# Startup ordering of the Vector engine against the Pool-written constants in a hand-synchronised GNN decay, residual and layer-norm kernel

A Trainium2 kernel in raw Bass, reviewed for correctness before it was run.

## The reference

~~~python
import numpy as np
import jax
import jax.numpy as jnp
def _softmax(x, axis=-1):
    return jax.nn.softmax(x, axis=axis)
def _gelu(x):
    return jax.nn.gelu(x, approximate=True)
def _silu(x):
    return jax.nn.silu(x)
def _sigmoid(x):
    return jax.nn.sigmoid(x)
def _layernorm(x, axis=-1, eps=1e-05):
    m = jnp.mean(x, axis=axis, keepdims=True)
    v = jnp.var(x, axis=axis, keepdims=True)
    return (x - m) / jnp.sqrt(v + eps)
def _scatter_add(tgt, idx, src, axis=0):
    return tgt.at[idx].add(src)
def _segment_sum(src, seg, n):
    return jax.ops.segment_sum(src, seg, n)
kernel_name = 'mk_adj_resnorm_d1_adj_r2_58db30'
def setup_inputs(seed: int=0):
    np.random.seed(seed)
    _w = jnp.asarray
    def _rec_inputs():
        import jax
        import jax.numpy as jnp
        _gk = jax.random.key(seed)
        x = -9.806e-05 + 1 * jax.random.normal(jax.random.fold_in(_gk, 1), (4096, 64), jnp.float32)
        _w = (1.0 + jnp.arange(4096, dtype=jnp.float32)) ** (-0.5)
        _w = _w / _w.mean()
        _pij = jnp.clip(0.00390625 * _w[:, None] * _w[None, :], 0.0, 1.0)
        _a = jax.random.uniform(jax.random.fold_in(_gk, 2), (4096, 4096)) < _pij
        _af = _a.astype(jnp.float32)
        adj = _af
        return (x, adj)
    x, adj = _rec_inputs()
    def _L0_gnn_setup():
        import jax, jax.numpy as jnp
        import numpy as np
        N, D_IN, D_OUT = (4096, 64, 64)
        MAX_NEIGH = 100
        DECAY = 0.5
        key = jax.random.key(seed)
        k1, k2, k3, k4 = jax.random.split(key, 4)
        stdv = 1.0 / np.sqrt(D_OUT)
        inputs = {'input': jax.random.normal(k1, (N, D_IN), dtype=jnp.float32), 'adj': jax.random.randint(k2, (N, N), 0, 2).astype(jnp.float32), 'weight': jax.random.uniform(k3, (D_IN, D_OUT), minval=-stdv, maxval=stdv, dtype=jnp.float32), 'bias': jax.random.uniform(k4, (D_OUT,), minval=-stdv, maxval=stdv, dtype=jnp.float32)}
        return inputs
    _L0_gnn_all = _L0_gnn_setup()
    _L0_gnn_in = {k: v for k, v in _L0_gnn_all.items() if k in ('weight', 'bias')}
    del _L0_gnn_all
    return {'x': x, 'adj': adj, 'L0_gnn_weight': _L0_gnn_in['weight'], 'L0_gnn_bias': _L0_gnn_in['bias']}
def reference(x, adj, L0_gnn_weight, L0_gnn_bias):
    import jax
    import jax.numpy as jnp
    def _L0_gnn_ref(input, adj, weight, bias):
        import jax, jax.numpy as jnp
        import numpy as np
        N, D_IN, D_OUT = (4096, 64, 64)
        MAX_NEIGH = 100
        DECAY = 0.5
        support = input @ weight
        mask = (adj != 0).astype(support.dtype)
        rank = jnp.cumsum(mask, axis=1)
        deg = rank[:, -1:]
        k = jnp.minimum(deg, float(MAX_NEIGH))
        pos = rank - (deg - k)
        w = mask * jnp.where(pos > 0, DECAY ** (k - pos), 0.0)
        out = w @ support + bias
        return out
    x = _layernorm(x + _L0_gnn_ref(x, adj, L0_gnn_weight, L0_gnn_bias), axis=-1)
    return x
_drawn_inputs = setup_inputs
def setup_inputs(seed=0):
    import zlib
    import numpy as np
    out = dict(_drawn_inputs(seed))
    spreads = {}
    factors = {}
    for name, (base, spread) in spreads.items():
        noise = np.random.default_rng([zlib.crc32(name.encode()), seed]).standard_normal(out[name].shape)
        drawn = base * np.exp(spread * noise) if base else spread * noise
        out[name] = jnp.asarray(drawn.astype(out[name].dtype))
    for name, factor in factors.items():
        out[name] = (out[name] * factor).astype(out[name].dtype)
    return out
~~~

## The kernel before

This version failed with a data race:

~~~text
RaceCondition: Single-core race (core 0)
READ(adj_sb0) without proper synchronization with prior op WRITE(adj_sb0) which is Pool instruction #16, but this READ is only synchronized with Pool instructions through #4.
Prior Instruction I-232 :  PL Memset out=[dt.float32@adj_sb0_set+4096:[[4158, 128], [1, 62]]] mode=Const constant=0  update:S[consts]++1
Current Instruction I-1649 : DVE TensorScalarPtr out=[dt.bfloat16@marks0_set+2176:[[4224, 128], [128, 16], [1, 126]]] in=[dt.float32@adj_sb0_set+2142:[[4158, 128], [1, 2016]], 0, 1] op0=AluOpType.not_equal reverse0=False op1=AluOpType.add reverse1=False apply_transpose=False is_tensor_scalar_addr=False is_scalar_tensor_tensor=False is_tensor_tensor_scan=False negate_second_output=False  update:S[masked]++1
~~~

~~~python
import concourse.bass as bass
from concourse import mybir
from contextlib import ExitStack
def gnn_decay_resnorm_kernel(nc: bass.Bass, x: bass.AP, adj: bass.AP, weight: bass.AP, bias: bass.AP, out: bass.AP):
    fp32, bf16, i16 = mybir.dt.float32, mybir.dt.bfloat16, mybir.dt.int16
    ALU = mybir.AluOpType
    ACT = mybir.ActivationFunctionType
    AX = mybir.AxisListType
    P = 128
    N, D = x.shape
    MAX_NEIGH = 100
    EPS = 1e-5
    LSB = 128
    REAL, CARRY, ONES = P - 2, P - 2, P - 1
    NB = -(-N // REAL)
    PAD = NB * REAL
    TILES = N // P
    U = 4
    GROUPS = TILES // U
    CHUNK = [7, 7, 7, 6, 6]
    CH0 = [0, 7, 14, 21, 27]
    K = len(CHUNK)
    CW = max(CHUNK) * P
    TR_BANK = [0, 1, 2, 0, 1]
    BY_DVE = (1, 3)
    RING = 4
    LAG = 3
    ABOVE = -LSB
    TAG = 2 ** 14
    SELF = TAG - LSB
    SCALE = 2.0 ** (127 - MAX_NEIGH)
    ONE0 = LSB * (MAX_NEIGH + 1) - TAG - (ABOVE * (REAL - 1) + SELF + ABOVE)
    assert sum(CHUNK) == NB and ONE0 == -28 * LSB
    x_rows = x.rearrange("(t p) d -> p t d", p=P)
    out_rows = out.rearrange("(t p) d -> p t d", p=P)
    ctx = ExitStack()
    with ctx:
        def sb(name, shape, dt):
            return ctx.enter_context(nc.sbuf_tensor(name, shape, dt))
        def pb(name, shape, dt):
            return ctx.enter_context(nc.psum_tensor(name, shape, dt))
        def sem(name):
            return ctx.enter_context(nc.semaphore(name))
        adj_sb = [sb(f"adj_sb{u}", [P, PAD], fp32) for u in range(U)]
        marks = [sb(f"marks{u}", [P, NB, P], bf16) for u in range(U)]
        marksT = [sb(f"marksT{n}", [P, CW], bf16) for n in range(RING)]
        weights = [sb(f"weights{n}", [P, CW], i16) for n in range(RING)]
        h64 = sb("h64", [P, NB, 64], bf16)
        h32 = sb("h32", [P, NB, 32], bf16)
        h16 = sb("h16", [P, NB, 16], bf16)
        h8 = sb("h8", [P, NB, 8], bf16)
        block_sum = sb("block_sum", [P, NB], fp32)
        c128 = sb("c128", [P, NB - 1], fp32)
        x_sb = sb("x_sb", [P, TILES, D], fp32)
        xT = sb("xT", [D, PAD], fp32)
        w_sb = sb("w_sb", [D, D], fp32)
        bias_sb = sb("bias_sb", [P, D], fp32)
        xb = sb("xb", [P, TILES, D], fp32)
        support = sb("support", [P, NB, D], fp32)
        rest = sb("rest", [P, NB, D], fp32)
        parts = sb("parts", [P, NB, 3, D], bf16)
        ident_f = sb("ident_f", [P, P], fp32)
        ident = sb("ident", [P, P], bf16)
        rule_f = sb("rule_f", [P, P], fp32)
        rule = sb("rule", [P, P], bf16)
        z = sb("z", [P, U, D], fp32)
        zx = sb("zx", [P, U, D], fp32)
        stats = sb("stats", [P, U, 6], fp32)
        mv = sb("mv", [P, U, 2], fp32)
        veps = sb("veps", [P, U], fp32)
        rstd = sb("rstd", [P, U], fp32)
        mhalf = sb("mhalf", [P, U], fp32)
        eps = sb("eps", [P, U], fp32)
        zeros = sb("zeros", [P, NB], fp32)
        ones = sb("ones", [P, NB], fp32)
        y = sb("y", [P, 2, U, D], fp32)
        tr_ps = [pb(f"tr_ps{n}", [P, 1024], bf16) for n in range(3)]
        bits_ps = pb("bits_ps", [P, 2, 1024], fp32)
        sum_ps = pb("sum_ps", [P, 512], fp32)
        flat_ps = bits_ps[:, :, :].rearrange("p a b -> p (a b)")
        sums = [sum_ps[:, h * 3 * D:(h + 1) * 3 * D] for h in range(2)]
        adj_in = [sem(f"adj_in{u}") for u in range(U)]
        x_in, w_in, bias_in, out_done = sem("x_in"), sem("w_in"), sem("bias_in"), sem("out_done")
        pool_step = sem("pool_step")
        consts = sem("consts")
        support_T = sem("support_T")
        xT_done = sem("xT_done")
        support_out = sem("support_out")
        split = sem("split")
        reset = sem("reset")
        masked = sem("masked")
        halved = sem("halved")
        carried = sem("carried")
        transposed = sem("transposed")
        marksT_act, marksT_dve = sem("marksT_act"), sem("marksT_dve")
        counted = sem("counted")
        weighed = sem("weighed")
        multiplied = sem("multiplied")
        summed = sem("summed")
        added = sem("added")
        bn1, bn2 = sem("bn1"), sem("bn2")
        norm = sem("norm")
        HSTEPS, NSTEPS = 5, 4
        block = ctx.enter_context(nc.Block())
        def act_copies(k):
            return len([n for n in range(k) if n not in BY_DVE])
        def dve_copies(k):
            return k - act_copies(k)
        def wait_marksT(eng, g, u, k):
            t = g * U + u
            if k in BY_DVE:
                eng.wait_ge(marksT_dve, t * dve_copies(K) + dve_copies(k + 1))
            else:
                eng.wait_ge(marksT_act, t * act_copies(K) + act_copies(k + 1))
        def back(g, u, k, lag):
            s = u * K + k - lag
            return g + s // (U * K), s // K % U, s % K
        @block.sync
        def _(sp):
            def load(g, u, first):
                if not first:
                    sp.wait_ge(masked, 2 * ((g - 1) * U + u + 1))
                sp.dma_start(adj_sb[u][:, 0:N], adj[bass.ds((g * U + u) * P, P), :]).then_inc(adj_in[u], 16)
            def store(g, half):
                sp.wait_ge(norm, NSTEPS * (g + 1))
                sp.dma_start(out_rows[:, bass.ds(g * U, U), :], y[:, half]).then_inc(out_done, 16)
            sp.dma_start(x_sb[:], x_rows).then_inc(x_in, 16)
            sp.dma_start(w_sb[:], weight).then_inc(w_in, 16)
            sp.dma_start(bias_sb[:], bias.rearrange("(o d) -> o d", o=1).broadcast_to([P, D])).then_inc(bias_in, 16)
            for u in range(U):
                load(0, u, True)
            for u in range(U):
                load(1, u, False)
            with sp.Fori(1, GROUPS // 2) as h:
                for i in range(2):
                    for u in range(U):
                        load(h * 2 + i, u, False)
                    store(h * 2 + i - 2, i)
            for i in range(2):
                store(GROUPS - 2 + i, i)
            sp.wait_ge(out_done, 16 * GROUPS)
        @block.gpsimd
        def _(pool):
            gp = nc.gpsimd
            n_step = [0]
            def step(ins):
                n_step[0] += 1
                ins.then_inc(pool_step, 1)
            def wait_steps():
                pool.wait_ge(pool_step, n_step[0])
            step(gp.memset(ident_f[:], 0.0))
            step(gp.iota(rule_f[:], pattern=[[-LSB, P]], base=ONE0, channel_multiplier=0,
                         allow_small_or_imprecise_dtypes=True))
            step(gp.memset(xT[:, N:PAD], 0.0))
            wait_steps()
            step(gp.affine_select(out=ident_f[:], in_=ident_f[:], compare_op=ALU.not_equal, fill=1.0, base=0,
                                  pattern=[[-1, P]], channel_multiplier=1))
            step(gp.affine_select(out=rule_f[:], in_=rule_f[:], compare_op=ALU.is_ge, fill=float(ABOVE), base=-ONES,
                                  pattern=[[0, P]], channel_multiplier=1))
            wait_steps()
            step(gp.affine_select(out=rule_f[:], in_=rule_f[:], compare_op=ALU.is_gt, fill=0.0, base=0,
                                  pattern=[[-1, P]], channel_multiplier=1))
            step(gp.tensor_copy(ident[:], ident_f[:]))
            wait_steps()
            step(gp.affine_select(out=rule_f[:], in_=rule_f[:], compare_op=ALU.not_equal, fill=float(SELF), base=0,
                                  pattern=[[-1, P]], channel_multiplier=1))
            wait_steps()
            step(gp.memset(rule_f[:, REAL:P], 0.0))
            wait_steps()
            gp.tensor_copy(rule[:], rule_f[:]).then_inc(consts, 1)
            for u in range(U):
                gp.memset(adj_sb[u][:, N:PAD], 0.0).then_inc(consts, 1)
                gp.memset(marks[u][:, :, CARRY:P], 1.0).then_inc(consts, 1)
            gp.memset(c128[:], float(P)).then_inc(consts, 1)
            gp.memset(parts[:], 0.0).then_inc(consts, 1)
            step(gp.memset(mhalf[:], -0.5))
            step(gp.memset(eps[:], EPS))
            step(gp.memset(zeros[:], 0.0))
            step(gp.memset(ones[:], 1.0))
            pool.wait_ge(consts, 2 * U + 3)
            R = REAL
            pool.wait_ge(support_out, 2)
            gp.tensor_copy(parts[0:R, :, 0, :], support[0:R]).then_inc(split, 1)
            pool.wait_ge(split, 1)
            gp.tensor_tensor(rest[0:R], support[0:R], parts[0:R, :, 0, :], ALU.subtract).then_inc(split, 1)
            pool.wait_ge(split, 2)
            gp.tensor_copy(parts[0:R, :, 1, :], rest[0:R]).then_inc(split, 1)
            pool.wait_ge(split, 3)
            gp.tensor_tensor(rest[0:R], rest[0:R], parts[0:R, :, 1, :], ALU.subtract).then_inc(split, 1)
            pool.wait_ge(split, 4)
            gp.tensor_copy(parts[0:R, :, 2, :], rest[0:R]).then_inc(split, 1)
            pool.wait_ge(x_in, 16)
            pool.wait_ge(bias_in, 16)
            step(gp.tensor_tensor(xb[:], x_sb[:], bias_sb[:, None, :].broadcast_to([P, TILES, D]), ALU.add))
            wait_steps()
            def normalise(g, half, first):
                pool.wait_ge(summed, U * (g + 1))
                gp.tensor_tensor(zx[:], z[:], xb[:, bass.ds(g * U, U), :], ALU.add).then_inc(added, 1)
                pool.wait_ge(bn2, U * (g + 1))
                gp.tensor_tensor(veps[:], mv[:, :, 1], eps[:], ALU.add).then_inc(norm, 1)
                pool.wait_ge(norm, NSTEPS * g + 1)
                gp.tensor_tensor(rstd[:], veps[:], mhalf[:], ALU.pow).then_inc(norm, 1)
                if not first:
                    pool.wait_ge(out_done, 16 * (g - 1))
                gp.tensor_tensor(y[:, half], zx[:], mv[:, :, 0:1].broadcast_to([P, U, D]),
                                 ALU.subtract).then_inc(norm, 1)
                pool.wait_ge(norm, NSTEPS * g + 3)
                gp.tensor_tensor(y[:, half], y[:, half], rstd[:, :, None].broadcast_to([P, U, D]),
                                 ALU.mult).then_inc(norm, 1)
            def reset_carries(g):
                for u in range(U):
                    pool.wait_ge(transposed, K * (g * U + u + 1))
                    gp.tensor_tensor(marks[u][:, :, CARRY], zeros[:], ones[:], ALU.add).then_inc(reset, 1)
            reset_carries(0)
            normalise(0, 0, True)
            reset_carries(1)
            normalise(1, 1, True)
            with pool.Fori(1, GROUPS // 2) as h:
                for i in range(2):
                    reset_carries(h * 2 + i)
                    normalise(h * 2 + i, i, False)
        @block.tensor
        def _(pe):
            mm = nc.tensor.matmul
            pe.wait_ge(consts, 2 * U + 3)
            pe.wait_ge(x_in, 16)
            for h in range(2):
                if h:
                    pe.wait_ge(xT_done, h)
                for n in range(TILES // 2):
                    last = nc.tensor.transpose(flat_ps[0:D, n * P:(n + 1) * P], x_sb[:, h * TILES // 2 + n, :],
                                               ident_f[:])
                last.then_inc(support_T, 1)
            pe.wait_ge(w_in, 16)
            pe.wait_ge(xT_done, 2)
            for b in range(NB):
                dst = flat_ps[0:REAL, b * D:(b + 1) * D] if b < NB - 1 else sum_ps[0:REAL, 0:D]
                last = mm(dst, xT[:, b * REAL:(b + 1) * REAL], w_sb[:], start=True, stop=True)
            last.then_inc(support_T, 1)
            def transposes(g, u, k, first):
                if k == 0:
                    pe.wait_ge(carried, g * U + u + 1)
                before = [n for n in range(u * K + k) if TR_BANK[n % K] == TR_BANK[k]]
                if before:
                    wait_marksT(pe, g, before[-1] // K, before[-1] % K)
                elif not first:
                    wait_marksT(pe, g - 1, U - 1, max(n for n in range(K) if TR_BANK[n] == TR_BANK[k]))
                for n in range(CHUNK[k]):
                    last = nc.tensor.transpose(tr_ps[TR_BANK[k]][:, n * P:(n + 1) * P],
                                               marks[u][:, CH0[k] + n, :], ident[:])
                last.then_inc(transposed, 1)
            def count(g, u, k, first):
                s = u * K + k
                wait_marksT(pe, g, u, k)
                if s >= 2 or not first:
                    pe.wait_ge(weighed, g * (U * K) + s - 1)
                else:
                    pe.wait_ge(support_out, 2)
                for c in range(0, CHUNK[k] * P, 512):
                    e = min(c + 512, CHUNK[k] * P)
                    last = mm(bits_ps[:, s % 2, c:e], rule[:], marksT[s % RING][:, c:e], start=True, stop=True)
                last.then_inc(counted, 1)
            def product(g, u, k, first):
                s = u * K + k
                pe.wait_ge(weighed, g * (U * K) + s + 1)
                if k == 0:
                    if u >= 2 or not first:
                        pe.wait_ge(summed, g * U + u - 1)
                    elif u == 0:
                        pe.wait_ge(split, 5)
                w = weights[s % RING][:].bitcast(bf16)
                for n in range(CHUNK[k]):
                    b = CH0[k] + n
                    last = mm(sums[u % 2], w[:, n * P:(n + 1) * P], parts[:, b].rearrange("p a d -> p (a d)"),
                              start=(b == 0), stop=(b == NB - 1))
                last.then_inc(multiplied, 1)
            def group(g, first):
                for u in range(U):
                    for k in range(K):
                        s = u * K + k
                        transposes(g, u, k, first)
                        for fn, lag in ((count, 1), (product, LAG)):
                            if s >= lag or not first:
                                fn(*back(g, u, k, lag), first and s >= lag)
            group(0, True)
            with pe.Fori(1, GROUPS) as g:
                group(g, False)
            for d in range(LAG):
                if d < 1:
                    count(GROUPS - 1, U - 1, K - 1, False)
                product(*back(GROUPS - 1, U - 1, K - 1, LAG - 1 - d), False)
        @block.scalar
        def _(act):
            H = N // 2
            for h in range(2):
                act.wait_ge(support_T, h + 1)
                nc.scalar.copy(xT[:, h * H:(h + 1) * H], flat_ps[0:D, 0:H]).then_inc(xT_done, 1)
            act.wait_ge(support_T, 3)
            nc.scalar.mul(support[0:REAL, 0:NB - 1, :].rearrange("p b d -> p (b d)"),
                          flat_ps[0:REAL, 0:(NB - 1) * D], SCALE).then_inc(support_out, 1)
            nc.scalar.mul(support[0:REAL, NB - 1, :], sum_ps[0:REAL, 0:D], SCALE).then_inc(support_out, 1)
            def copy_marks(g, u, k, first):
                s = u * K + k
                act.wait_ge(transposed, g * (U * K) + s + 1)
                if s >= RING or not first:
                    act.wait_ge(counted, g * (U * K) + s + 1 - RING)
                c = CHUNK[k] * P
                nc.scalar.copy(marksT[s % RING][:, 0:c].bitcast(fp32),
                               tr_ps[TR_BANK[k]][:, 0:c].bitcast(fp32)).then_inc(marksT_act, 1)
            def weigh(g, u, k, first):
                s = u * K + k
                act.wait_ge(counted, g * (U * K) + s + 1)
                if s >= RING or not first:
                    act.wait_ge(multiplied, g * (U * K) + s + 1 - RING)
                c = CHUNK[k] * P
                nc.scalar.activation(weights[s % RING][:, 0:c], bits_ps[:, s % 2, 0:c],
                                     ACT.Relu).then_inc(weighed, 1)
            def group(g, first):
                for u in range(U):
                    for k in range(K):
                        if k not in BY_DVE:
                            copy_marks(g, u, k, first)
                        s = u * K + k
                        if s >= 1 or not first:
                            weigh(*back(g, u, k, 1), first and s >= 1)
            group(0, True)
            with act.Fori(1, GROUPS) as g:
                group(g, False)
            weigh(GROUPS - 1, U - 1, K - 1, False)
        @block.vector
        def _(dve):
            v = nc.vector
            HALF = NB // 2 + 1
            def mark(g, u, part, first):
                lo, hi = (0, HALF) if part == 0 else (HALF, NB)
                if part == 0:
                    dve.wait_ge(adj_in[u], 16 * (g + 1))
                    if not first:
                        dve.wait_ge(reset, (g - 1) * U + u + 1)
                v.tensor_scalar(marks[u][:, lo:hi, 0:REAL],
                                adj_sb[u][:, lo * REAL:hi * REAL].rearrange("p (b c) -> p b c", c=REAL),
                                0.0, 1.0, ALU.not_equal, ALU.add).then_inc(masked, 1)
            def block_sums(g, u, steps):
                t = g * U + u
                src = [marks[u], h64, h32, h16]
                dst = [h64, h32, h16, h8]
                for n in steps:
                    if n == 0:
                        dve.wait_ge(masked, 2 * t + 2)
                    else:
                        dve.wait_ge(halved, HSTEPS * t + n)
                    if n < 4:
                        w = 64 >> n
                        v.tensor_tensor(dst[n][:, :, :], src[n][:, :, 0:w], src[n][:, :, w:2 * w],
                                        ALU.add).then_inc(halved, 1)
                    elif n == 4:
                        v.tensor_reduce(block_sum[:], h8[:, :, :], AX.X, ALU.add).then_inc(halved, 1)
                    else:
                        v.tensor_tensor_scan(marks[u][:, NB - 2::-1, CARRY], block_sum[:, NB - 1:0:-1], c128[:],
                                             1.0, ALU.add, ALU.subtract).then_inc(carried, 1)
            def copy_marks(g, u, k, first):
                s = u * K + k
                dve.wait_ge(transposed, g * (U * K) + s + 1)
                if s >= RING or not first:
                    dve.wait_ge(counted, g * (U * K) + s + 1 - RING)
                c = CHUNK[k] * P
                v.tensor_copy(marksT[s % RING][:, 0:c].bitcast(fp32),
                              tr_ps[TR_BANK[k]][:, 0:c].bitcast(fp32)).then_inc(marksT_dve, 1)
            def add_parts(g, u, first):
                dve.wait_ge(multiplied, K * (g * U + u + 1))
                if u == 0 and not first:
                    dve.wait_ge(added, g)
                v.tensor_reduce(z[:, u, :], sums[u % 2].rearrange("p (a d) -> p d a", a=3), AX.X,
                                ALU.add).then_inc(summed, 1)
            def statistics(g, first):
                dve.wait_ge(added, g + 1)
                for u in range(U):
                    v.bn_stats(stats[:, u, :], zx[:, u, :]).then_inc(bn1, 1)
            def wait_statistics(g, first):
                dve.wait_ge(bn1, U * (g + 1))
                if not first:
                    dve.wait_ge(norm, NSTEPS * g)
            def aggregate():
                for u in range(U):
                    v.bn_aggr(mv[:, u, :], stats[:, u, :]).then_inc(bn2, 1)
            def tile(g, u, first):
                tile0 = first and u == 0
                if u == 3 and not first:
                    wait_statistics(g - 1, False)
                mark(g, u, 0, first)
                if u == 3 and not first:
                    aggregate()
                if not tile0:
                    g1, u1 = (g, u - 1) if u else (g - 1, U - 1)
                    copy_marks(g1, u1, 1, first)
                mark(g, u, 1, first)
                block_sums(g, u, (0,))
                if not tile0:
                    copy_marks(g1, u1, 3, first)
                block_sums(g, u, (1, 2, 3, 4, 5))
                if not (first and u < 2):
                    add_parts(*((g, u - 2, first) if u >= 2 else (g - 1, u + 2, False)))
                if u == 2 and not first:
                    statistics(g - 1, False)
            for u in range(U):
                tile(0, u, True)
            with dve.Fori(1, GROUPS) as g:
                for u in range(U):
                    tile(g, u, False)
            G = GROUPS - 1
            add_parts(G, U - 2, False)
            copy_marks(G, U - 1, 1, False)
            copy_marks(G, U - 1, 3, False)
            add_parts(G, U - 1, False)
            statistics(G, False)
            wait_statistics(G, False)
            aggregate()
_INS = ['x', 'adj', 'L0_gnn_weight', 'L0_gnn_bias']
_OUTS = [((4096, 64), 'float32')]
def kernel(**inputs):
    import numpy as _np
    import concourse.bacc as _bacc
    from concourse import mybir as _mybir
    from concourse.bass_utils import run_bass_kernel_spmd as _run
    nc = _bacc.Bacc("TRN2", target_bir_lowering=False, num_devices=1)
    arrays, args = {}, []
    for name in _INS:
        a = _np.ascontiguousarray(inputs[name])
        arrays[f"in_{name}_dram"] = a
        args.append(nc.dram_tensor(f"in_{name}_dram", a.shape, _mybir.dt.from_np(a.dtype), kind="ExternalInput").ap())
    for i, (shape, dtype) in enumerate(_OUTS):
        dt = _mybir.dt.from_np(_np.dtype(dtype))
        args.append(nc.dram_tensor(f"out_{i}_dram", shape, dt, kind="ExternalOutput").ap())
    gnn_decay_resnorm_kernel(nc, *args)
    r = _run(nc, [arrays], core_ids=[0])
    return r.results[0]["out_0_dram"]
~~~

## The change

The kernel turns each adjacency row into decay weights by building bf16 exponents with a rule matmul. It multiplies those weights by a three-way bf16 split of `x @ W`, adds the residual and bias, and normalises each row. All five engines run a software pipeline over 32 row tiles, ordered by explicit semaphores. This version makes the Vector engine wait for the Pool's constant fills (the zero tails of `adj_sb`, the carry and ones columns of `marks`, `c128`) before its first tile.

~~~diff
--- before.py
+++ after.py
@@ -401,8 +401,9 @@
                 if not (first and u < 2):
                     add_parts(*((g, u - 2, first) if u >= 2 else (g - 1, u + 2, False)))
                 if u == 2 and not first:
                     statistics(g - 1, False)
+            dve.wait_ge(consts, 2 * U + 3)
             for u in range(U):
                 tile(0, u, True)
             with dve.Fori(1, GROUPS) as g:
                 for u in range(U):
~~~

## The check

The check is the build for the chip, then a run in the instruction-level simulator with its race detector on. The run must end, and the outputs must be finite and agree with the reference within bounds. The ways it can end:

A. it passes
B. a data race: two accesses to the same memory (SBUF, PSUM or DRAM) that nothing orders, a PSUM bank conflict among them
C. a semaphore race: a wait that different increments can meet, or an increment or clear that is not ordered with a wait and can change what the wait sees
D. deadlock or hang: instructions wait on each other for ever, whether the build finds the cycle, the simulator stops, or the run times out
E. NaN or inf turns up in an output or on the way
F. wrong values: finite, but they differ from the reference by more than the check allows
G. a read of memory that was never written or still holds another tile's data, or an access out of bounds
H. the build refuses the kernel: no space, an operand or instruction that the hardware rules do not allow, or a check of the builder such as low-precision accumulation
I. the chip stops the program with an error

## The review, before the run

**The added wait.** `consts` receives one increment from the `rule` copy, two per `u` from the `adj_sb` tails and `marks` columns, one from `c128` and one from `parts`. That is 1 + 8 + 2 = 11 = `2 * U + 3`, all from Pool. None of these fills depends on DVE, so the wait ends. It orders the reported tail read, the carry and ones columns, and `c128`.

**Buffers found ordered.**
- `adj_sb[u]`: `load` waits `masked` for both halves of the previous tile. Each `adj_in[u]` has one DMA in flight.
- `marks[u]`: PE waits `carried`, Pool's reset waits `transposed`, and the next `mark` waits `reset`.
- `h64` to `h8`: the `halved` waits cover them. `block_sum` is covered through `carried`, then `transposed`, then `copy_marks`.
- `tr_ps`: each reuse waits for the last copy out of that bank.
- `marksT`, `weights`, `bits_ps`: the distances 4, 4 and 2 match `counted`, `multiplied` and `weighed`.
- `z`, `zx`, `stats`, `mv`, `rstd`: closed by `added`, `bn1`, `bn2` and `norm`.
- Space: about 188 KiB of SBUF per partition and exactly 8 PSUM banks.

**Numerics.** For a set mark with `a` ones after it, the rule gives 128·(100 − a). Read as bf16 this is 2^(−27−a), and `SCALE` = 2^27 restores 2^−a. A clear mark goes negative and Relu zeroes it. `SELF` = 127·128 and the ones row, 128·(28 + j) in magnitude, are exact in bf16. Carries above 256 round, but they are already past the cutoff of 100.

**Weaker places.**
- Both `sums` halves share one bank. `product` for tile T+1 waits only for `summed` of tile T−1, so it may write that bank while `add_parts` reads tile T's half. The columns are disjoint and the accumulation groups are sequential, so values survive. The Trainium skill's PSUM page nevertheless treats concurrent engine access to one bank and quadrant as a collision. A checker working by bank without regard to timing could object.
- `out_done` is shared by two stores that may both be in flight when Pool waits `16 * (g - 1)`.

**Least trusted: the DVE epilogue against PE's lagged order.** In the loop, `tile` T issues `copy_marks` for tile T−1 before `add_parts` for T−2. After the loop the order is reversed:

`add_parts(G, U - 2, False)`
`copy_marks(G, U - 1, 1, False)`

1. `add_parts(7, 2)` waits `multiplied` ≥ 5·(28 + 2 + 1) = 155. The 155th product is tile 30, k = 4, which is index 14 in the last group.
2. With `LAG = 3`, PE issues that product at s = 17, that is u = 3, k = 2. There the loop over `((count, 1), (product, LAG))` runs `count` first, on index 16, which is (7, 3, 1).
3. That `count` calls `wait_marksT` with k = 1, which is in `BY_DVE`. It needs `marksT_dve` ≥ 31·2 + 1 = 63.
4. Tiles 1 to 31 supply two DVE copies each, so the loop ends at 62. The 63rd is the `copy_marks(G, U - 1, 1, False)` queued behind `add_parts`.

DVE therefore waits for product 155 with `multiplied` at 154. PE waits for copy 63 before it can issue that product. Each engine runs its stream in order, so neither moves.

No other engine breaks the cycle. ACT never increments `marksT_dve`. Pool stops in `reset_carries(7)` short of 160 on `transposed`, and SP stops on `norm` ≥ 32 for the last store.

Inside the loop the same dependency is safe because the copies come first. Only the epilogue closes the cycle, and the added wait does not affect it. The run should reach the last tile and hang unless a checker stops it earlier over the shared bank or `out_done`.

A 2%, B 12%, C 6%, D 76%, E 1%, F 1%, G 1%, H 1%, I 0%

Forecast: D

## The result

The version failed with a data race.

~~~text
PsumBankConflict: PSUM bank conflict (core 0): DVE READ(sum_ps) and the earlier PE WRITE(sum_ps) both use PSUM bank 7, partitions 0-31, and nothing orders them: the earlier instruction is PE instruction #196 and engine DVE is only synchronized with PE instructions through #172. Two engines may not access one 2048-byte PSUM bank within the same 32-partition quadrant at the same time, reads included and whether or not their bytes overlap (here partitions 0-127 on PE and 0-127 on DVE): the bank is one single-ported RAM per partition and the hardware does not arbitrate. On trn2 the NEFF runs to completion and NRT reports TRAINIUM_NC_ERROR_TYPE_PSUM_COLLISION (NRT_EXEC_COMPLETED_WITH_ERR, code 1004), a colliding read can return corrupted data and a colliding Activation or DVE write is mostly dropped; measured for every pairing of a PE write, an Activation read or write and a DVE read or write in one block, clean across quadrants and across banks. Order the two with a semaphore wait, or put them on different banks. (neuron-cc's scheduler fences such pairs, in a pass concourse does not run; Tile serializes the accesses to each PSUM bank.)
Prior Instruction I-637 :  PE Matmult out=[dt.float32@sum_ps_set+192:[[512, 128], [1, 192]]] in=[dt.bfloat16@parts_set+2496:[[6336, 128], [1, 192]], dt.bfloat16@weights2_set+768:[[896, 128], [1, 128]]] start_tensor_calc=False stop_tensor_calc=False tile_size=(128, 128) tile_position=(0, 0)  update:S[multiplied]++1
Current Instruction I-1704 : DVE TensorReduce wait:S[multiplied]>=5 out=[dt.float32@z_set:[[256, 128], [1, 64]]] in=[dt.float32@sum_ps_set:[[512, 128], [1, 64], [64, 3]]] op=AluOpType.add axis=AxisListType.X  update:S[summed]++1
~~~

## The repair

A later version passed the same check. Against the failing version:

~~~diff
--- before.py
+++ after.py
@@ -21,7 +21,6 @@
     CH0 = [0, 7, 14, 21, 27]
     K = len(CHUNK)
     CW = max(CHUNK) * P
-    TR_BANK = [0, 1, 2, 0, 1]
     BY_DVE = (1, 3)
     RING = 4
     LAG = 3
@@ -74,13 +73,14 @@
         zeros = sb("zeros", [P, NB], fp32)
         ones = sb("ones", [P, NB], fp32)
         y = sb("y", [P, 2, U, D], fp32)
-        tr_ps = [pb(f"tr_ps{n}", [P, 1024], bf16) for n in range(3)]
+        tr_ps = [pb(f"tr_ps{n}", [P, 1024], bf16) for n in range(2)]
         bits_ps = pb("bits_ps", [P, 2, 1024], fp32)
-        sum_ps = pb("sum_ps", [P, 512], fp32)
+        sum_ps = [pb(f"sum_ps{n}", [P, 512], fp32) for n in range(2)]
         flat_ps = bits_ps[:, :, :].rearrange("p a b -> p (a b)")
-        sums = [sum_ps[:, h * 3 * D:(h + 1) * 3 * D] for h in range(2)]
+        sums = [sum_ps[n][:, 0:3 * D] for n in range(2)]
         adj_in = [sem(f"adj_in{u}") for u in range(U)]
-        x_in, w_in, bias_in, out_done = sem("x_in"), sem("w_in"), sem("bias_in"), sem("out_done")
+        x_in, w_in, bias_in = sem("x_in"), sem("w_in"), sem("bias_in")
+        out_done = [sem(f"out_done{n}") for n in range(2)]
         pool_step = sem("pool_step")
         consts = sem("consts")
         support_T = sem("support_T")
@@ -123,7 +123,7 @@
                 sp.dma_start(adj_sb[u][:, 0:N], adj[bass.ds((g * U + u) * P, P), :]).then_inc(adj_in[u], 16)
             def store(g, half):
                 sp.wait_ge(norm, NSTEPS * (g + 1))
-                sp.dma_start(out_rows[:, bass.ds(g * U, U), :], y[:, half]).then_inc(out_done, 16)
+                sp.dma_start(out_rows[:, bass.ds(g * U, U), :], y[:, half]).then_inc(out_done[half], 16)
             sp.dma_start(x_sb[:], x_rows).then_inc(x_in, 16)
             sp.dma_start(w_sb[:], weight).then_inc(w_in, 16)
             sp.dma_start(bias_sb[:], bias.rearrange("(o d) -> o d", o=1).broadcast_to([P, D])).then_inc(bias_in, 16)
@@ -138,7 +138,8 @@
                     store(h * 2 + i - 2, i)
             for i in range(2):
                 store(GROUPS - 2 + i, i)
-            sp.wait_ge(out_done, 16 * GROUPS)
+            for i in range(2):
+                sp.wait_ge(out_done[i], 16 * GROUPS // 2)
         @block.gpsimd
         def _(pool):
             gp = nc.gpsimd
@@ -193,15 +194,15 @@
             pool.wait_ge(bias_in, 16)
             step(gp.tensor_tensor(xb[:], x_sb[:], bias_sb[:, None, :].broadcast_to([P, TILES, D]), ALU.add))
             wait_steps()
-            def normalise(g, half, first):
+            def normalise(g, half, stored):
                 pool.wait_ge(summed, U * (g + 1))
                 gp.tensor_tensor(zx[:], z[:], xb[:, bass.ds(g * U, U), :], ALU.add).then_inc(added, 1)
                 pool.wait_ge(bn2, U * (g + 1))
                 gp.tensor_tensor(veps[:], mv[:, :, 1], eps[:], ALU.add).then_inc(norm, 1)
                 pool.wait_ge(norm, NSTEPS * g + 1)
                 gp.tensor_tensor(rstd[:], veps[:], mhalf[:], ALU.pow).then_inc(norm, 1)
-                if not first:
-                    pool.wait_ge(out_done, 16 * (g - 1))
+                if stored is not None:
+                    pool.wait_ge(out_done[half], 16 * stored)
                 gp.tensor_tensor(y[:, half], zx[:], mv[:, :, 0:1].broadcast_to([P, U, D]),
                                  ALU.subtract).then_inc(norm, 1)
                 pool.wait_ge(norm, NSTEPS * g + 3)
@@ -212,13 +213,13 @@
                     pool.wait_ge(transposed, K * (g * U + u + 1))
                     gp.tensor_tensor(marks[u][:, :, CARRY], zeros[:], ones[:], ALU.add).then_inc(reset, 1)
             reset_carries(0)
-            normalise(0, 0, True)
+            normalise(0, 0, None)
             reset_carries(1)
-            normalise(1, 1, True)
+            normalise(1, 1, None)
             with pool.Fori(1, GROUPS // 2) as h:
                 for i in range(2):
                     reset_carries(h * 2 + i)
-                    normalise(h * 2 + i, i, False)
+                    normalise(h * 2 + i, i, h)
         @block.tensor
         def _(pe):
             mm = nc.tensor.matmul
@@ -234,19 +235,17 @@
             pe.wait_ge(w_in, 16)
             pe.wait_ge(xT_done, 2)
             for b in range(NB):
-                dst = flat_ps[0:REAL, b * D:(b + 1) * D] if b < NB - 1 else sum_ps[0:REAL, 0:D]
+                dst = flat_ps[0:REAL, b * D:(b + 1) * D] if b < NB - 1 else sum_ps[0][0:REAL, 0:D]
                 last = mm(dst, xT[:, b * REAL:(b + 1) * REAL], w_sb[:], start=True, stop=True)
             last.then_inc(support_T, 1)
             def transposes(g, u, k, first):
                 if k == 0:
                     pe.wait_ge(carried, g * U + u + 1)
-                before = [n for n in range(u * K + k) if TR_BANK[n % K] == TR_BANK[k]]
-                if before:
-                    wait_marksT(pe, g, before[-1] // K, before[-1] % K)
-                elif not first:
-                    wait_marksT(pe, g - 1, U - 1, max(n for n in range(K) if TR_BANK[n] == TR_BANK[k]))
+                s = u * K + k
+                if s >= 2 or not first:
+                    wait_marksT(pe, *back(g, u, k, 2))
                 for n in range(CHUNK[k]):
-                    last = nc.tensor.transpose(tr_ps[TR_BANK[k]][:, n * P:(n + 1) * P],
+                    last = nc.tensor.transpose(tr_ps[s % 2][:, n * P:(n + 1) * P],
                                                marks[u][:, CH0[k] + n, :], ident[:])
                 last.then_inc(transposed, 1)
             def count(g, u, k, first):
@@ -298,7 +297,7 @@
             act.wait_ge(support_T, 3)
             nc.scalar.mul(support[0:REAL, 0:NB - 1, :].rearrange("p b d -> p (b d)"),
                           flat_ps[0:REAL, 0:(NB - 1) * D], SCALE).then_inc(support_out, 1)
-            nc.scalar.mul(support[0:REAL, NB - 1, :], sum_ps[0:REAL, 0:D], SCALE).then_inc(support_out, 1)
+            nc.scalar.mul(support[0:REAL, NB - 1, :], sum_ps[0][0:REAL, 0:D], SCALE).then_inc(support_out, 1)
             def copy_marks(g, u, k, first):
                 s = u * K + k
                 act.wait_ge(transposed, g * (U * K) + s + 1)
@@ -306,7 +305,7 @@
                     act.wait_ge(counted, g * (U * K) + s + 1 - RING)
                 c = CHUNK[k] * P
                 nc.scalar.copy(marksT[s % RING][:, 0:c].bitcast(fp32),
-                               tr_ps[TR_BANK[k]][:, 0:c].bitcast(fp32)).then_inc(marksT_act, 1)
+                               tr_ps[s % 2][:, 0:c].bitcast(fp32)).then_inc(marksT_act, 1)
             def weigh(g, u, k, first):
                 s = u * K + k
                 act.wait_ge(counted, g * (U * K) + s + 1)
@@ -365,7 +364,7 @@
                     dve.wait_ge(counted, g * (U * K) + s + 1 - RING)
                 c = CHUNK[k] * P
                 v.tensor_copy(marksT[s % RING][:, 0:c].bitcast(fp32),
-                              tr_ps[TR_BANK[k]][:, 0:c].bitcast(fp32)).then_inc(marksT_dve, 1)
+                              tr_ps[s % 2][:, 0:c].bitcast(fp32)).then_inc(marksT_dve, 1)
             def add_parts(g, u, first):
                 dve.wait_ge(multiplied, K * (g * U + u + 1))
                 if u == 0 and not first:
@@ -409,8 +408,8 @@
                 for u in range(U):
                     tile(g, u, False)
             G = GROUPS - 1
+            copy_marks(G, U - 1, 1, False)
             add_parts(G, U - 2, False)
-            copy_marks(G, U - 1, 1, False)
             copy_marks(G, U - 1, 3, False)
             add_parts(G, U - 1, False)
             statistics(G, False)
~~~

## Which parts matter

Each of these was run through the same check:

- only the part of the repair at lines 221 to 237 (from `normalise(h * 2 + i, i, False)`) of the failing version: was refused by the build ("ValueError: Cannot take boolean of RuntimeValue at compile time! Try & or | instead /   line 435, in kernel: gnn_decay_resnorm_kernel(nc, *args) /   line 142, in gnn_decay_resnorm_kernel: @block.gpsimd")
- only the part of the repair at lines 243 to 301 (from `before = [n for n in range(u * K + k) if TR_BANK[n % K] == TR_BANK[k]]`) of the failing version: was refused by the build ("IndexError: too many indices for AP: access pattern is 1-dimensional, but 2 were indexed /   line 433, in kernel: gnn_decay_resnorm_kernel(nc, *args) /   line 290, in gnn_decay_resnorm_kernel: @block.scalar")
- only the part of the repair at lines 309 to 413 (from `tr_ps[TR_BANK[k]][:, 0:c].bitcast(fp32)).then_inc(marksT_act, 1)`) of the failing version: failed with a data race ("PsumBankConflict: PSUM bank conflict (core 0): Activation READ(tr_ps0) and the earlier PE WRITE(tr_ps0) both use PSUM bank 0, partitions 0-31, and nothing orders them: the earlier instruction is PE instruction #96 and engine Activation is only synchronized with PE instructions through #88. Two engines may not access one 2048-byte PSUM bank within the same 32-partition quadrant at the same time, reads included and whether or not their bytes overlap (here partitions 0-127 on PE and 0-127 on Activation): the bank is one single-ported RAM per partition and t")
- the repair without its part at lines 196 to 217 (from `def normalise(g, half, first):`) of the failing version: was refused by the build ("ValueError: Cannot take boolean of RuntimeValue at compile time! Try & or | instead /   line 434, in kernel: gnn_decay_resnorm_kernel(nc, *args) /   line 143, in gnn_decay_resnorm_kernel: @block.gpsimd")

## Why

**The fault.** Both halves of the product accumulator sit in one bank. `sum_ps = pb("sum_ps", [P, 512], fp32)` is 512 fp32 per partition, exactly 2048 bytes. `sums = [sum_ps[:, h * 3 * D:(h + 1) * 3 * D] for h in range(2)]` cuts it into two column ranges, used by alternate tiles. The semaphores order only accesses to the same half. `add_parts` waits for its own tile's products, and `product` at `k == 0` waits `pe.wait_ge(summed, g * U + u - 1)`, which covers the tile two back. Tile 1 of the first group takes neither branch and does not wait on `summed` at all.

**The message, counted.**
- The reader has `wait:S[multiplied]>=5`, `z_set` at offset 0 and `sum_ps_set` at offset 0. It is `add_parts(0, 0)`, called from `tile(0, 2, True)`.
- The writer has `sum_ps_set+192` (odd `u`), `parts_set+2496` (2496 / 192 = block 13) and `weights2` (s = 6). It is the last matmul of `product` for tile 1, k = 1.
- PE set-up is 32 transposes and 33 matmuls, 65 in all. Steps s = 0 to 7 add 7, 9, 9, 15, 15, 16, 15 and 15, reaching #166.
- The six transposes of s = 8 end at #172. DVE knows of them because `copy_marks(0, 1, 3)`, earlier in the same `tile` call, waits for `transposed` ≥ 9.
- Then come 2 count and 7 product matmuls (#181), 6 transposes (#187), 2 count matmuls (#189) and 7 product matmuls (#196).

The DVE read therefore knows PE only through #172, and PE has written the same bank at #196. This happens in the first group. The added `dve.wait_ge(consts, 2 * U + 3)` plays no part in the conflict. The earlier report on `adj_sb0` is gone. The shared bank was already in the previous version, whose run stopped sooner.

**What the repair does.** It makes `sum_ps` two tensors, with `sums = [sum_ps[n][:, 0:3 * D] for n in range(2)]`, so alternate tiles use different banks. The existing waits then suffice: a tile's products wait for the add of the previous tile in that bank, and the add waits for that tile's products. By the code this orders the accesses and does not merely silence the check.

All eight banks were taken (3 `tr_ps`, 4 `bits_ps`, 1 `sum_ps`), so `tr_ps` drops from three to two. That forces a new rotation on PE, ACT and DVE; the repair uses `tr_ps[s % 2]` with the new `wait_marksT(pe, *back(g, u, k, 2))`. `U * K` is 20, so the parity carries across loop trips. `sum_ps[0]` in the projection and in the ACT copy follows from the list.

The run of lines 309 to 413 alone shows that the indexing must change together. ACT and DVE used `s % 2` while PE still wrote by `TR_BANK`, and the run failed on `tr_ps0`. PE #96 is the last transpose of s = 3, written to bank 0, while ACT at s = 2 knows PE only through #88.

**Lines with no part in this message.** These are the split of `out_done`, the `stored` argument of `normalise`, and the moved `copy_marks(G, U - 1, 1, False)`. Counting shows that the old order of that last pair is a deadlock. `add_parts(7, 2)` precedes the 63rd DVE copy and waits for product 155; PE needs that copy before it can issue product 155. The move removes this cycle.

**Not settled.** The other partial runs were refused by the build over mismatched halves of an edit, so they isolate nothing. No run has the separate banks with the old epilogue, or with the shared `out_done`.

## On a chip

Yes, where the two accesses overlap in time: the Trainium skill's PSUM page measures a TensorE write against a VectorE read in one bank and quadrant as a `PSUM_COLLISION` (status 1004) that can return wrong data to the reader, disjoint columns included. Whether these two instructions would overlap on a given run depends on timing that nothing shown settles. By the count under Why, the old epilogue should also hang; no run shows it.

## The review in hindsight

The review named the cause but chose another letter. It saw that both `sums` halves share one bank and that a tile's products wait only for the add two tiles back. It then wrote "The columns are disjoint and the accumulation groups are sequential, so values survive" and, though it cited the PSUM page, left the point at a checker that "could object".

Disjoint columns are no defence: the PSUM page counts by bank and quadrant, measures the error for disjoint columns too, and reports that colliding readers mostly get wrong data. The review had already seen that no wait holds `product` of tile T+1 behind `add_parts` of tile T. What was missing was to hold that against outcome B, which lists a PSUM bank conflict among accesses that nothing orders. The first such pair is `product` of tile 1 against `add_parts(0, 0)`: for `u == 1` in the first group neither branch of the `if k == 0` block waits.

It allowed that a checker might stop the run earlier over the shared bank, but did not place that fault by trip. The unordered read is in `tile(0, 2, True)`, and the epilogue cycle needs the last tile. The deadlock arithmetic itself holds on a recount, and the repair swaps exactly those two lines, but no run above reached it. Its finding that the added `consts` wait ends and orders the reported tail read was right.

## What to carry to other kernels

On PSUM, ask for ordering per bank and 32-partition quadrant, not per column range. Two column halves of a double buffer inside one 2 KiB bank, on the same partitions, are one resource, and waits that protect each half separately can leave a conflict between two engines. When a run stops at one race, look along the trace for the next unordered pair, and place each suspected fault by trip, since the earliest decides the result. When a tensor's bank rotation changes, change the index in every engine together: the run with the ACT and DVE indices changed but not PE's failed on `tr_ps0`.
